# A change to a kernel

A Trainium2 kernel in raw Bass. Each change is traced through the code before it is run; then its result is given, and at the end why.

## The inputs

The reference program's inputs, by name, type and shape:

~~~text
x: float32 [16, 128, 128]
ctx_1024: float32 [16, 128, 128]
g_xattn: float32 [2]
g_ffn: float32 [2]
L0_xattn_w_q: float32 [128, 128]
L0_xattn_b_q: float32 [128]
L0_xattn_w_k: float32 [128, 128]
L0_xattn_b_k: float32 [128]
L0_xattn_w_v: float32 [128, 128]
L0_xattn_b_v: float32 [128]
L0_xattn_w_o: float32 [128, 128]
L0_xattn_b_o: float32 [128]
L0_ffn_gate_w: float32 [128, 64]
L0_ffn_shared_gate_w: float32 [128, 1]
L0_ffn_shared_gate_up_w: float32 [128, 512]
L0_ffn_shared_down_w: float32 [256, 128]
L0_ffn_expert_gate_up_w: float32 [64, 128, 128]
L0_ffn_expert_down_w: float32 [64, 64, 128]
L1_xattn_Wq: float32 [128, 128]
L1_xattn_bq: float32 [128]
L1_xattn_Wk: float32 [128, 128]
L1_xattn_bk: float32 [128]
L1_xattn_Wv: float32 [128, 128]
L1_xattn_bv: float32 [128]
L1_xattn_Wo: float32 [128, 128]
L1_xattn_bo: float32 [128]
L1_ffn_W: float32 [128, 128]
L1_ffn_b: float32 [128]
L1_ffn_V_r: float32 [128, 32]
L1_ffn_C: float32 [128, 32]
~~~

## The kernel

This version passes the check below. Parts that the changes do not touch are left out, as marked.

~~~python
from contextlib import ExitStack
import numpy as np
import concourse.bass as bass
from concourse import mybir
F32 = mybir.dt.float32
F16 = mybir.dt.float16
BF16 = mybir.dt.bfloat16
I32 = mybir.dt.int32
I16 = mybir.dt.int16
ALU = mybir.AluOpType
ACT = mybir.ActivationFunctionType
AXX = mybir.AxisListType.X
P = 128
NB = 16
D = 128
# ... lines 16 to 20 left out
EXPERTS, TOPK, CAP = 64, 8, 64
FE = 64
FS = 256
SLOTS = EXPERTS * CAP
EG = 16
NG = EXPERTS // EG
DIG = 8
# ... lines 28 to 34 stand in the diff
    p = np.arange(P)
    c[:, C_ID:C_ID + P] = np.eye(P)
    c[:, C_TRI:C_TRI + P] = p[:, None] < p[None, :]
# ... lines 38 to 44 stand in the diff
def program(nc, x, ctx, consts, wqkvo, bcol, brow, gates, gate_w, sgu, sdown, egu, edown,
            ffn_wt, ffn_vt, ffn_ct, out):
    with ExitStack() as es:
        def sb(name, shape, dt=F32):
            return es.enter_context(nc.sbuf_tensor(name, shape, dt))
        def sem(name):
            return es.enter_context(nc.semaphore(name))
        bank = [es.enter_context(nc.psum_tensor(f"bank{i}", [P, 512], F32)) for i in range(8)]
        table = nc.dram_tensor("token_table", (T + 1, ROW), F32).ap()
        parts = nc.dram_tensor("expert_parts", (T * TOPK, D), F32).ap()
        X = sb("X", [P, NB, D])
        CON = sb("CON", [P, NCONST])
        W = sb("W", [P, 2, 4, D])
        BC = sb("BC", [P, 2, 3])
        WV = [W[:, layer, 2, :] for layer in range(2)]
        WV_slots = [bass.AP(v.tensor, v.offset + 16, [v.ap[0], [32, J], [-16, 2], [1, 16]]) for v in WV]
        NBO = 3 * D
# ... lines 62 to 72 left out
        DIGS = sb("DIGS", [P, NG, DIG, EG], I16)
        ident = CON[:, C_ID:C_ID + P]
# ... lines 75 to 77 left out
        HL = sb("HL", [P, 2, 2, P], F16)
        SEL = sb("SEL", [P, 2, 2, G, P], F16)
        QS = sb("QS", [P, 2, G, P], F16)
        STORE_A = sb("STORE_A", [P, 2048])
        STORE_B = sb("STORE_B", [P, 2048])
        KS = sb("KS", [P, 2, G, P], F16)
        VM = sb("VM", [P, 2, G, D])
        VM_p = VM[:, :, :, :].rearrange("p b g d -> p b (g d)")
        VM_blocks = [bass.AP(v.tensor, v.offset, [v.ap[0], [32, J], [D + DH, G], [1, DH]]) for v in (VM_p[:, 0, :], VM_p[:, 1, :])]
        NM = sb("NM", [P, G, J], BF16)
# ... lines 88 to 90 left out
        CT_den = bass.AP(CT_v.tensor, CT_v.offset - 16, [CT_v.ap[0], [64, 4], [48, 2], [1, 2]])
# ... lines 92 to 95 left out
        MV = sb("MV", [P, NB, 2])
        MV_now = sb("MV_now", [P, 2])
        RS3 = sb("RS3", [P, NB, 1])
        RS = RS3[:, :, 0]
        VE = sb("VE", [P, NB])
        TB = sb("TB", [P, NB, ROW])
        XNT = sb("XNT", [P, T])
        GW = sb("GW", [P, EXPERTS + 1])
        SGU = sb("SGU", [P, 2 * FS])
        SD = sb("SD", [P, 2, D])
        EGU = sb("EGU", [P, EXPERTS, 2 * FE])
        ED = sb("ED", [P, EXPERTS // 2, D])
        ROUTE = sb("ROUTE", [P, 4, NB, EXPERTS])
        LG = ROUTE[:, 0, :, :]
        LM = sb("LM", [P, NB, EXPERTS])
        MASK = sb("MASK", [P, NB, EXPERTS], BF16)
        POS = ROUTE[:, 1, :, :]
        COUNT = ROUTE[:, 2, :, :]
        SLOT3 = ROUTE[:, 3, :, :].rearrange("p n e -> p (n e)").bitcast(I16).rearrange("p (w n e) -> p w n e", w=2, n=NB)
        SLOT, HI = SLOT3[:, 0, :, :], SLOT3[:, 1, :, :]
        LOW = sb("LOW", [P, NB, EXPERTS], I16)
        TOP = sb("TOP", [P, NB, 8])
        SUMS = sb("SUMS", [P, NB])
# ... lines 119 to 135 stand in the diff
        SH = sb("SH", [P, 4, D])
        PART = YS[:, 0:4 * TOPK, :].rearrange("p (b k) d -> p b (k d)", b=4)
        HALF = H1[:, :]
        QUARTER = TG[:, 0:256]
        YSUM = sb("YSUM", [P, 2, D])
        STATS_T = sb("STATS_T", [P, 2, 6])
        MV_T = sb("MV_T", [P, 2, 2])
        VAR_T = sb("VAR_T", [P, 2, 1])
        RS_T = sb("RS_T", [P, 2, 1])
        minus_half = sb("minus_half", [P, NB])
        FIRST = sb("FIRST", [1, 1])
        NTOP = sb("NTOP", [P, NB])
        TOPX = sb("TOPX", [P, NB, TOPK])
        ZERO = PART[:, 0, :]
        WF = sb("WF", [P, D])
        FWT = sb("FWT", [P, D])
        FVC = sb("FVC", [32, 2, D])
        zrow = sb("zrow", [1, ROW])
        OT = EGU[:, 0:NB, :].rearrange("p (m n) d -> p m n d", m=4)
        ld_con, ld_w, ld_b, ld_moe, ld_ffn = (sem(n) for n in ("ld_con", "ld_w", "ld_b", "ld_moe", "ld_ffn"))
        ld_shared = sem("ld_shared")
        ld_x = [sem(f"ld_x{m}") for m in range(4)]
        ld_w0, sel_zero, vm_zero, sel_set = sem("ld_w0"), sem("sel_zero"), sem("vm_zero"), sem("sel_set")
        cx_in = [sem("cx_in0"), sem("cx_in1")]
        const_set, dve_set, bias_mm, bias_set = sem("const_set"), sem("dve_set"), sem("bias_mm"), sem("bias_set")
        gates_done = sem("gates_done")
        max_mm, max_got, score_mm, exp_done, pv_mm = (sem(n) for n in ("max_mm", "max_got", "score_mm", "exp_done", "pv_mm"))
        xn_done, tr_mm, xc_done = sem("xn_done"), sem("tr_mm"), sem("xc_done")
        qk_mm, hi_done, split_done = sem("qk_mm"), sem("hi_done"), sem("split_done")
        qs_mm, q_stacked = sem("qs_mm"), sem("q_stacked")
        ks_mm, k_stacked = sem("ks_mm"), sem("k_stacked")
        v_mm, v_done = sem("v_mm"), sem("v_done")
        recip_done, ctx_done, o_mm, x_done, stat_done, mv_done = (
            sem(n) for n in ("recip_done", "ctx_done", "o_mm", "x_done", "stat_done", "mv_done"))
        ctx_turned, ctx_scaled = sem("ctx_turned"), sem("ctx_scaled")
        aggr_done = sem("aggr_done")
        zero_set, zero_st = sem("zero_set"), sem("zero_st")
        e_var, e_rs, e_xn, e_tr, e_xt = (sem(n) for n in ("e_var", "e_rs", "e_xn", "e_tr", "e_xt"))
        m_lg, m_lgc, m_top, m_exp, m_step, m_mask, m_less, m_inv = (
            sem(n) for n in ("m_lg", "m_lgc", "m_top", "m_exp", "m_step", "m_mask", "m_less", "m_inv"))
# ... lines 176 to 184 stand in the diff
        p_first, p_step, p_sum, p_x, p_stat, p_aggr, p_var, p_rs = (
            sem(n) for n in ("p_first", "p_step", "p_sum", "p_x", "p_stat", "p_aggr", "p_var", "p_rs"))
        f_mm, f_x = sem("f_mm"), sem("f_x")
        f_st = sem("f_st")
        x_v = x.rearrange("(n p) d -> p n d", p=P)
        ctx_v = ctx.rearrange("(n p) d -> n p d", p=P)
        out_v = out.rearrange("(m n p) d -> m p n d", p=P, n=4)
        parts_z = parts.rearrange("(b a r) d -> b a (r d)", b=NB, a=P)
        egu_v = egu.rearrange("(b e) h f -> b h e f", b=NB)
        edown_v = edown.rearrange("(b k u) i h -> b (u i) k h", b=NB, u=2)
        parts_v = parts.rearrange("(n p k) d -> n p (k d)", p=P, k=TOPK)
        def wait(eng, semaphore, value):
            if isinstance(value, int) and value <= 0:
                return
            eng.wait_ge(semaphore, value)
# ... lines 200 to 210 left out
        def _(sp):
            sp.dma_start(X[:, 0:4, :], x_v[:, 0:4, :]).then_inc(ld_x[0], 16)
            sp.dma_start(CON[:, :], consts).then_inc(ld_con, 16)
            def ctx_tile(i, p, B, last):
                wait(sp, tr_mm, B - 1)
                b = i * 2 + p
                sp.dma_start(CXB[:, p, :], ctx_v[b, :, :]).then_inc(cx_in[p], 16)
            for p in range(2):
                ctx_tile(0, p, p, False)
            for m in range(1, 4):
                sp.dma_start(X[:, 4 * m:4 * m + 4, :], x_v[:, 4 * m:4 * m + 4, :]).then_inc(ld_x[m], 16)
            sp.dma_start(GW[:, :], gate_w).then_inc(ld_shared, 16)
            sp.dma_start(SGU[:, :], sgu).then_inc(ld_shared, 16)
            sp.dma_start(SD[:, :, :], sdown.rearrange("(c p) d -> p c d", p=P)).then_inc(ld_shared, 16)
            sp.wait_ge(zero_set, 2)
            sp.dma_start(table[0:1, :], zrow[:, :]).then_inc(zero_st, 16)
            def later_loads(b):
                ne, nk = EXPERTS // NB, EXPERTS // 2 // NB
                sp.dma_start(EGU[:, bass.ds(b * ne, ne), :], egu_v[b, :, :, :]).then_inc(ld_moe, 16)
                sp.dma_start(ED[:, bass.ds(b * nk, nk), :], edown_v[b, :, :, :]).then_inc(ld_moe, 16)
                sp.dma_start(parts_z[b, :, :], ZERO).then_inc(zero_st, 16)
            for b in range(2):
                later_loads(b)
            with sp.Fori(1, NB // 2) as i:
                for p in range(2):
# ... lines 236 to 238 left out
            sp.wait_ge(e_xn, 5)
            sp.dma_start(rows_v[:, :, 0:D], TB[:, :, 0:D]).then_inc(m_tabw, 16)
            sp.wait_ge(m_w, 1)
            sp.wait_ge(m_dest, 1)
            sp.dma_start(rows_v[:, :, D:ROW], TB[:, :, D:ROW]).then_inc(m_tabw, 16)
            for p in range(2):
                ctx_tile(0, p, NB + p, False)
            sp.wait_ge(y_st, 16 * CH)
            def parts_tile(i, p, n):
                sp.dma_start(PART[:, p, :], parts_v[i * 2 + p, :, :]).then_inc(p_in[p], 16)
            for n in range(4):
                sp.dma_start(PART[:, n, :], parts_v[n, :, :]).then_inc(p_in[n], 16)
# ... lines 251 to 262 left out
            for m in range(4):
                sp.wait_ge(f_x, m + 1)
                sp.dma_start(out_v[m], OT[:, m, :, :]).then_inc(f_st, 16)
            sp.wait_ge(f_st, 64)
        @block.gpsimd
        def _(pool):
# ... lines 269 to 271 left out
            pool.memset(ones_b[:, :], 1.0).then_inc(const_set, 1)
# ... lines 273 to 278 left out
                row = 16 * (s < 2) + s % 2
                pool.memset(ones[:, :, :, row:row + 1], 1.0).then_inc(vm_zero, 1)
            pool.wait_ge(p_rs, 1)
# ... lines 282 to 288 stand in the diff
            rsqrt_of_variances(2, 4, 8)
            rsqrt_of_variances(3, 8, NB)
            rsqrt_of_variances(4, 0, 12)
# ... lines 292 to 294 left out
            pool.tensor_tensor(TB[:, :, D + EXPERTS:ROW], COUNT[:, :, :],
                               CON[:, C_TOK8:C_TOK8 + NB].rearrange("p (n o) -> p n o", o=1).to_broadcast([P, NB, EXPERTS]),
                               ALU.add).then_inc(m_dest, 1)
            pool.wait_ge(m_exp, 4)
            pool.wait_ge(m_inv, 1)
            pool.tensor_tensor(TB[:, :, D:D + EXPERTS], LM[:, :, :],
                               SUMS[:, :].rearrange("p (n o) -> p n o", o=1).to_broadcast([P, NB, EXPERTS]),
                               ALU.mult).then_inc(m_w, 1)
            pool.wait_ge(zero_st, 16 * (NB + 1))
            pool.wait_ge(m_tabw, 32)
            for g in range(NG):
                pool.wait_ge(m_idx, 1)
# ... lines 307 to 313 stand in the diff
                    c = g * DIG + s
                    pool.wait_ge(g_ys, 2 * g + s // 4 + 1)
                    pool.indirect_dma_start(parts[:, :], bass.IndirectOffsetOnAxis(ap=DST[:, c:c + 1], axis=0),
                                            YS[:, c, :], None, bounds_check=T * TOPK - 1,
                                            oob_is_err=False).then_inc(y_st, 16)
            def tile_sum(p, n, arrived):
                pool.wait_ge(p_in[p], arrived)
                wait(pool, p_sum, n - 2)
                pool.tensor_tensor(HALF[:, :], PART[:, p, 0:512], PART[:, p, 512:1024], ALU.add).then_inc(p_step, 1)
                pool.wait_ge(p_step, n * 2 - 3)
                pool.tensor_tensor(QUARTER[:, :], HALF[:, 0:256], HALF[:, 256:512], ALU.add).then_inc(p_step, 1)
                pool.wait_ge(p_step, n * 2 - 2)
                wait(pool, p_x, n - 1)
                pool.tensor_tensor(YSUM[:, p % 2, :], QUARTER[:, 0:128], QUARTER[:, 128:256], ALU.add).then_inc(p_sum, 1)
# ... lines 328 to 348 left out
        def _(pe):
# ... lines 350 to 363 left out
            def qk_project(layer, p, B):
                wait(pe, xc_done, B + 1)
                for which in range(2):
                    mm = pe.matmul(bank[7][:, which * D:(which + 1) * D], W[:, layer, which, :],
                                   XC[:, p, which * D:(which + 1) * D], start=True, stop=True)
                mm.then_inc(qk_mm, 1)
            def stack(which, done, o):
                for g in range(G):
                    for part in range(2):
                        mm = pe.matmul(bank[o][:, g * P:(g + 1) * P], SEL[:, which, part, g, :], HL[:, which, part, :],
# ... lines 374 to 387 left out
            def first_max_pass(B):
                wait(pe, q_stacked, B + 1)
                wait(pe, k_stacked, B + 1)
                for c in range(J):
                    for g in range(2):
                        mm = max_matmul(0, g, c)
                        if c == J - 1:
                            mm.then_inc(max_mm, 1)
            def max_and_scores(pm, hm, p, h, B):
                wait(pe, max_got, B * 4 + (2 * h + 2))
                wait(pe, exp_done, B * 4 + 2 * h)
                for c in range(J):
                    for u in range(2):
                        mm = max_matmul(pm, 2 * hm + u, c)
# ... lines 402 to 411 left out
            def subtract_max(p, h, B):
                for g in (2 * h, 2 * h + 1):
                    t = bank[2 + g % 2]
                    for c in range(J):
                        mm = pe.matmul(t[:, c * P:(c + 1) * P], NM[:, g, c:c + 1].to_broadcast([P, P]), negid_b[:, :],
                                       start=False, stop=(c == J - 1), skip_group_check=True)
                    mm.then_inc(score_mm, 1)
            def weighted(p, h, B):
# ... lines 420 to 423 left out
                for g in (2 * h, 2 * h + 1):
                    r, slot = g // 2, (g + 2) % G
                    for j in range(J):
                        mm = pe.matmul(bank[6][32 * j:32 * j + 32, r * P:(r + 1) * P], VM[:, p, slot, 32 * j:32 * j + 32],
# ... lines 428 to 434 left out
            def transposed_tiles(layer, m):
                pe.wait_ge(e_xn, 5 * layer + m + 1)
                wait(pe, e_xt, 4 * layer + m)
                for n in range(4):
                    if 4 * m + n == NB - 1:
                        pe.wait_ge(e_xn, 5 * layer + 5)
                    mm = pe.transpose(bank[4][:, n * P:(n + 1) * P], TB[:, 4 * m + n, 0:D], ident)
                mm.then_inc(e_tr, 1)
            def logits(m):
                pe.wait_ge(ld_shared, 48)
                pe.wait_ge(e_xt, m + 1)
                for n in range(4):
                    t = 4 * m + n
                    mm = pe.matmul(bank[m][:, n * 65:(n + 1) * 65], XNT[:, t * P:(t + 1) * P], GW[:, :],
                                   start=True, stop=True)
                mm.then_inc(m_lg, 1)
            def last_products(m):
                pe.wait_ge(e_xt, 4 + m + 1)
                for n in range(4):
# ... lines 454 to 456 left out
                    mm = pe.matmul(bank[m][:, n * P:(n + 1) * P], ones_b[:, :], B3[:, 2 * D:NBO],
# ... lines 458 to 460 left out
            def attention(layer):
# ... lines 462 to 480 left out
                def step(i, p, B, last):
# ... lines 482 to 484 left out
                    for h in range(2):
# ... lines 486 to 512 left out
                        else:
# ... lines 514 to 526 left out
                            if b == 1 and layer == 0:
                                pe.wait_ge(const_set, 4)
# ... lines 529 to 531 left out
                        elif b != 0:
# ... lines 533 to 535 left out
                o_project(layer, 0, B0 + NB - 2)
                next_products[layer](2)
                o_project(layer, 1, B0 + NB - 1)
# ... lines 539 to 545 stand in the diff
                for n in range(4):
                    for c in range(2):
                        mm = pe.matmul(bank[4][:, n * P:(n + 1) * P], HS[:, c, n * P:(n + 1) * P], SD[:, c, :],
                                       start=(c == 0), stop=(c == 1))
                mm.then_inc(h_dn, 1)
# ... lines 551 to 554 left out
            for t in range(7):
                pe.matmul(bank[6][:, (t + 1) * 64:512], ones_b[:, :], MASK[:, t:t + 1, :].to_broadcast([P, 7 - t, 64]),
# ... lines 557 to 560 left out
            for t in range(8):
                pe.matmul(bank[7][:, :], ones_b[:, :], MASK[:, t:t + 1, :].to_broadcast([P, 8, 64]),
                          start=(t == 0), stop=False)
            logits(3)
            def token_numbers(t):
                pe.wait_ge(m_hot, t + 1)
                for g in range(NG):
                    mm = pe.matmul(bank[5][:, g * P:(g + 1) * P], HOT[:, 0, t, g, :, :],
                                   HOT[:, 1, t, g, :, :], start=(t == 0 and g == 0),
                                   stop=(t == NB - 1), skip_group_check=True)
                return mm
# ... lines 572 to 575 left out
            for t in range(8, 15):
                pe.matmul(bank[7][:, (t - 7) * 64:512], ones_b[:, :], MASK[:, t:t + 1, :].to_broadcast([P, 15 - t, 64]),
                          start=False, stop=False)
            pe.matmul(bank[7][:, :], tri_b[:, :], chosen, start=False, stop=False)
            pe.matmul(bank[7][:, :], off_b[:, :], chosen, start=False, stop=True).then_inc(m_pos, 1)
# ... lines 581 to 625 stand in the diff
            shared_up(0, 1)
            pe.wait_ge(h_act, 1)
            shared_up(1, 0)
            shared_down(0)
            pe.wait_ge(h_sh, 1)
            shared_up(1, 1)
            shared_down(1)
# ... lines 633 to 655 stand in the diff
            pe.wait_ge(h_act, 5)
            shared_down(2)
            shared_up(3, 0)
# ... lines 659 to 665 stand in the diff
            last_products(3)
        @block.scalar
        def _(act):
            act.dma_start(W[:, 0, :, :], wqkvo[:, 0, :, :]).then_inc(ld_w0, 16)
            act.dma_start(BC[:, :, :], bcol).then_inc(ld_w0, 16)
            act.wait_ge(const_set, 1)
            act.activation(FIRST[:, :], ones_b[0:1, 0:1], ACT.Tanh)
            act.dma_start(W[:, 1, :, :], wqkvo[:, 1, :, :]).then_inc(ld_w, 16)
            act.dma_start(GT[:, :], gates.rearrange("(a n) -> a n", a=1).to_broadcast([P, 4])).then_inc(ld_b, 16)
            act.dma_start(BR[:, :], brow.rearrange("(a n) -> a n", a=1).to_broadcast([P, NBO])).then_inc(ld_b, 16)
# ... lines 676 to 678 left out
            def transposed(p, B, o=4):
                wait(act, tr_mm, B + 1)
                wait(act, v_mm, B - 1)
                act.activation(XC[:, p, :], bank[o][:, 0:2 * D], ACT.Copy).then_inc(xc_done, 1)
# ... lines 683 to 762 left out
            def logit_exponentials(m):
                act.wait_ge(m_top, m + 1)
                for t in range(4 * m, 4 * m + 4):
                    ins = act.activation(LM[:, t, :], LG[:, t, :], ACT.Exp, bias=NTOP[:, t:t + 1])
                ins.then_inc(m_exp, 1)
# ... lines 768 to 773 left out
            act.activation(SG[:, :], SG[:, :], ACT.Tanh, scale=0.5).then_inc(m_less, 1)
            for t in range(NB):
# ... lines 776 to 780 left out
                act.wait_ge(m_raw, t + 1)
                act.activation(HOT[:, 1, t, :, :, :], HOT[:, 1, t, :, :, :], ACT.Copy,
                               scale=CON[:, C_TOK + t:C_TOK + t + 1]).then_inc(m_hot, 1)
# ... lines 784 to 821 stand in the diff
            shared_tanh(3, 1)
            attention(1)
            transposed_tiles(1, 3)
        @block.vector
        def _(dve):
            def variances(lo, hi):
                dve.tensor_scalar(VE[:, lo:hi], MV[:, lo:hi, 1], EPS, None, ALU.add).then_inc(e_var, 1)
            def normalised(layer, i, p, B):
                wait(dve, tr_mm, B - 1)
                b = i * 2 + p
                if layer == 0:
                    mean, scale = MV[:, b, 0:1], RS3[:, b, :]
                else:
                    dve.wait_ge(p_rs, B + (2 - NB))
                    mean, scale = MV_T[:, p, 0:1], RS_T[:, p, :]
                dve.tensor_scalar(XN[:, p, :], X[:, b, :], mean, scale, ALU.subtract, ALU.mult).then_inc(xn_done, 1)
# ... lines 838 to 851 left out
            def tile_variance_out(p, n):
                dve.wait_ge(p_aggr, n + 1)
                dve.tensor_scalar(VAR_T[:, p, :], MV_T[:, p, 1:2], EPS, None, ALU.add).then_inc(p_var, 1)
# ... lines 855 to 868 left out
            for p in range(2):
                normalised(0, 0, p, p)
            dve.wait_ge(ld_con, 16)
# ... lines 872 to 879 stand in the diff
                for t in range(2):
                    for which, term in ((0, 2 * t + part), (1, 2 * part + t)):
# ... lines 882 to 887 stand in the diff
                dve.tensor_tensor(WF[:, :], bank[6][:, 2 * D:3 * D], FWT[:, :], ALU.add).then_inc(bias_set, 1)
                dve.tensor_tensor(BR[:, 0:2 * D], bank[6][:, 0:2 * D], BR[:, 0:2 * D], ALU.add).then_inc(bias_set, 1)
            def bias_high_part():
                dve.wait_ge(bias_set, 2)
                dve.tensor_copy(BR_part[:, 0, :], BR[:, :]).then_inc(dve_set, 1)
                dve.wait_ge(dve_set, 3)
                dve.tensor_tensor(BR_rest[:, :], BR[:, :], BR_part[:, 0, :], ALU.subtract).then_inc(dve_set, 1)
            def bias_middle_part():
                dve.wait_ge(dve_set, 4)
                dve.tensor_copy(BR_part[:, 1, :], BR_rest[:, :]).then_inc(dve_set, 1)
            def bias_low_part():
                dve.wait_ge(dve_set, 5)
                dve.tensor_tensor(BR[:, :], BR_rest[:, :], BR_part[:, 1, :], ALU.subtract).then_inc(dve_set, 1)
            def bias_rows():
                dve.wait_ge(const_set, 4)
                dve.tensor_copy(B3[0:1, 0:NBO], BR_part[0:1, 0, :])
                dve.tensor_copy(B3[32:33, 0:NBO], BR_part[32:33, 1, :])
                dve.wait_ge(dve_set, 6)
# ... lines 906 to 911 left out
            def low_parts(layer, B):
                wait(dve, hi_done, B + 1)
                for which in range(2):
                    ins = dve.scalar_tensor_tensor(out=HL[:, which, 1, :], in0=bank[7][:, which * D:(which + 1) * D],
# ... lines 916 to 950 left out
            def link(ins):
                routing_steps[0] += 1
                ins.then_inc(m_step, 1)
                dve.wait_ge(m_step, routing_steps[0])
            def next_tiles(layer, m):
                dve.wait_ge(e_rs, 3 * layer + max(m - 2, 0) + 4)
                for t in range(4 * m, 4 * m + 4) if m < 3 else range(12, NB - 1) if m == 3 else range(NB - 1, NB):
                    ins = dve.tensor_scalar(TB[:, t, 0:D], X[:, t, :], MV[:, t, 0:1], RS[:, t:t + 1],
                                            ALU.subtract, ALU.mult)
                ins.then_inc(e_xn, 1)
            def best(m):
                c = slice(4 * m, 4 * m + 4)
                dve.wait_ge(m_lgc, m + 1)
                for t in range(4 * m, 4 * m + 4):
                    ins = dve.max(TOP[:, t, :], LG[:, t, :])
                link(ins)
                for t in range(4 * m, 4 * m + 4):
                    ins = dve.match_replace(POS[:, t, :], TOP[:, t, :], LG[:, t, :], -3.0e38)
# ... lines 969 to 1134 left out
            def one_hots(t):
                for w, digit in ((0, HI), (1, LOW)):
                    of_tile = digit[:, t, :].rearrange("p (g o e) -> p g o e", g=NG, o=1)
                    ins = dve.tensor_tensor(HOT[:, w, t, :, :, :], of_tile.to_broadcast([P, NG, DIG, EG]),
                                            DIGS[:, :, :, :], ALU.is_equal)
                ins.then_inc(m_raw, 1)
# ... lines 1141 to 1147 left out
            dve.tensor_tensor_scan(COUNT[:, :, :].rearrange(flat), MASK[:, :, :].rearrange(flat),
                                   MASK[:, :, :].rearrange(flat), 0.0, ALU.add, ALU.bypass).then_inc(m_scan, 1)
            dve.wait_ge(m_less, 1)
            dve.tensor_tensor(TOPX[:, :, :], TOP[:, :, :], TOP[:, :, 0:1].to_broadcast([P, NB, TOPK]),
                              ALU.subtract).then_inc(m_less, 1)
            slots(1)
            for t in range(8, NB):
                one_hots(t)
                if t == 9:
                    dve.wait_ge(m_less, 3)
                    link(dve.tensor_reduce(SUMS[:, :], TOPX[:, :, :], AXX, ALU.add))
                    link(dve.reciprocal(SUMS[:, :], SUMS[:, :]))
# ... lines 1160 to 1178 stand in the diff
                dve.tensor_tensor(SH[:, :, :], bank[4][:, :].rearrange("p (n d) -> p n d", n=4),
                                  SG[:, 4 * m:4 * m + 4].rearrange("p (n o) -> p n o", o=1).to_broadcast([P, 4, D]),
                                  ALU.mult).then_inc(h_sh, 1)
                dve.wait_ge(h_sh, m + 1)
# ... lines 1183 to 1229 stand in the diff
            shared_hidden(3, 0)
            shared_hidden(3, 1)
            shared_out(3)
            attention(1)
            last_out(2)
            last_out(3)
def kernel(x, ctx_1024, g_xattn, g_ffn, L0_xattn_w_q, L0_xattn_b_q, L0_xattn_w_k, L0_xattn_b_k, L0_xattn_w_v,
# ... lines 1237 to 1242 left out
    a = np.asarray
# ... lines 1244 to 1274 left out
~~~

## The check

Each version is built for the chip and then run in the instruction-level simulator with its race detector on. The run must end, and the outputs must be finite and agree with the reference within bounds. A version can fail by a data race, a semaphore race, a deadlock, NaN or inf, wrong values, a read of memory that it has not written, or a refusal by the build. The simulator fills memory that was never written with NaN and refuses most reads of bytes that still belong to an earlier tile. The race detector takes semaphore waits and drains, with what follows from them, as order. Queue order serves between TensorE's matmuls and transposes, except in the row-tile case below; on another engine it does not order a compute instruction's write after an earlier compute instruction's read, whatever the distance. It also counts as data races, when nothing orders them, two engines on one PSUM bank and 32-partition quadrant, reads included; two matmuls from different row tiles of one tiling mode into one bank and quadrant; and two Pool instructions in which different Q7 cores both read or both write the same 16 partitions, the cores being counted from each operand's start partition. A wait on an engine's compute instruction covers its earlier compute instructions. Most reads of SBUF or PSUM bytes last written under another tensor's name are refused, padding included.

## Change 1, to the kernel above

~~~diff
--- before.py
+++ after.py
@@ -28,7 +28,7 @@
 CH = NG * DIG
 ROW = 256
 EPS = 1e-5
-C_ID, C_TRI, C_QUAD, C_OWN, C_DIG, C_TOK, C_TOK8 = 0, 128, 256, 260, 276, 284, 300
+C_ID, C_TRI, C_QUAD, C_OWN, C_HIGH, C_TOK, C_TOK8 = 0, 128, 256, 260, 276, 284, 300
 NCONST = 316
 def shape_constants():
     c = np.zeros((P, NCONST), np.float32)
@@ -38,7 +38,7 @@
     for j in range(J):
         c[:, C_QUAD + j] = p // 32 == j
     c[:, C_OWN:C_OWN + EG] = p[:, None] % EG == np.arange(EG)[None, :]
-    c[:, C_DIG:C_DIG + DIG] = np.arange(DIG)
+    c[:, C_HIGH:C_HIGH + DIG] = p[:, None] // EG == np.arange(DIG)[None, :]
     c[:, C_TOK:C_TOK + NB] = p[:, None] + P * np.arange(NB)[None, :] + 1
     c[:, C_TOK8:C_TOK8 + NB] = TOPK * (p[:, None] + P * np.arange(NB)[None, :]) - TOPK * np.arange(NB)[None, :] - 1
     return c
@@ -119,17 +119,15 @@
         SG = sb("SG", [P, NB])
         HOT = BIG[:, :].bitcast(F16).rearrange("p (w n g s e) -> p w n g s e", w=2, n=NB, g=NG, s=DIG)
         GA = BIG[:, :].rearrange("p (c r) -> p c r", r=ROW)
-        IDX = sb("IDX", [P, NG, DIG, EG])
-        IDF = sb("IDF", [P, CH])
+        IDX = sb("IDX", [P, NG, DIG, EG], F16)
+        SPREAD = sb("SPREAD", [P, 200], F16)
         IDI = sb("IDI", [P, CH], I32)
-        OWNP = sb("OWNP", [P, DIG, 2, EG])
         WD = sb("WD", [P, CH, 2])
         DST = sb("DST", [P, CH], I32)
-        XG = STORE_A[:, :].rearrange("p (b s n) -> p b s n", b=2, s=DIG)
+        XG = STORE_A[:, :].rearrange("p (b n) -> p b n", b=2)
         TG = sb("TG", [P, 512])
         H1 = sb("H1", [P, 512])
-        AH = sb("AH", [P, EG // 2, 2, CAP])
-        YT = sb("YT", [P, DIG, DIG, EG // 2, 2])
+        AH = sb("AH", [P, 2, 4, 2, CAP])
         YS = ROUTE[:, :, :, :].rearrange("p a n e -> p (a n e)").rearrange("p (c d) -> p c d", d=D)
         TS_ = STORE_B[:, 0:1024].rearrange("p (c n) -> p c n", c=2)
         HS = STORE_B[:, 1024:2048].rearrange("p (c n) -> p c n", c=2)
@@ -176,9 +174,11 @@
         m_scan, m_w, m_dest, m_raw, m_slot = sem("m_scan"), sem("m_w"), sem("m_dest"), sem("m_raw"), sem("m_slot")
         m_pos, m_hot, m_ids, m_idx = sem("m_pos"), sem("m_hot"), sem("m_ids"), sem("m_idx")
         m_tab, m_tabw = sem("m_tab"), sem("m_tabw")
-        g_in = [sem(f"g_in{g}") for g in range(NG)]
-        g_tr, g_xt, g_up, g_tanh, g_h1, g_act, g_dn, g_yt, g_bk, g_ys, g_wd, g_own = (
-            sem(n) for n in ("g_tr", "g_xt", "g_up", "g_tanh", "g_h1", "g_act", "g_dn", "g_yt", "g_bk", "g_ys", "g_wd", "g_own"))
+        spread_zero, spread_set, m_own, m_ids_slots = (
+            sem(n) for n in ("spread_zero", "spread_set", "m_own", "m_ids_slots"))
+        g_in = [sem(f"g_in{q}") for q in range(2 * NG)]
+        g_tr, g_xt, g_gate, g_up, g_tanh, g_h1, g_act, g_dn, g_ys, g_wd = (
+            sem(n) for n in ("g_tr", "g_xt", "g_gate", "g_up", "g_tanh", "g_h1", "g_act", "g_dn", "g_ys", "g_wd"))
         y_st = sem("y_st")
         h_mm, h_tanh, h_h1, h_act, h_dn, h_sh, h_x = (sem(n) for n in ("h_mm", "h_tanh", "h_h1", "h_act", "h_dn", "h_sh", "h_x"))
         p_in = [sem(f"p_in{b}") for b in range(4)]
@@ -282,7 +282,8 @@
             rsqrt_of_variances(1, 0, 4)
             pool.memset(B3[:, :], 0.0).then_inc(const_set, 1)
             pool.memset(zrow[:, :], float(T * TOPK)).then_inc(const_set, 1)
-            pool.memset(AH[:, :, :, :], 0.0).then_inc(const_set, 1)
+            pool.memset(AH[:, :, :, :, :], 0.0).then_inc(const_set, 1)
+            pool.memset(SPREAD[:, :], 0.0).then_inc(spread_zero, 1)
             pool.memset(ZERO, 0.0).then_inc(zero_set, 1)
             pool.wait_ge(const_set, 4)
             pool.memset(zrow[:, 0:D + EXPERTS], 0.0).then_inc(zero_set, 1)
@@ -307,7 +308,7 @@
                 for s in range(DIG):
                     c = g * DIG + s
                     pool.indirect_dma_start(GA[:, c, :], None, table[:, :],
-                                            bass.IndirectOffsetOnAxis(ap=IDI[:, c:c + 1], axis=0)).then_inc(g_in[g], 16)
+                                            bass.IndirectOffsetOnAxis(ap=IDI[:, c:c + 1], axis=0)).then_inc(g_in[c // 4], 16)
             for g in range(NG):
                 pool.wait_ge(g_wd, g + 1)
                 for s in range(DIG):
@@ -539,7 +540,7 @@
             attention(0)
             def shared_up(m, c):
                 for w in range(2):
-                    pe.matmul(bank[4 * c + w][:, :], SGU[:, (2 * w + c) * P:(2 * w + c + 1) * P],
+                    pe.matmul(bank[(0 if m < 2 else 2, 4)[c] + w][:, :], SGU[:, (2 * w + c) * P:(2 * w + c + 1) * P],
                               XNT[:, m * 512:(m + 1) * 512], start=True, stop=True).then_inc(h_mm, 1)
             def shared_down(m):
                 pe.wait_ge(h_act, 2 * m + 2)
@@ -581,45 +582,43 @@
             for t in range(4, NB):
                 mm = token_numbers(t)
             mm.then_inc(m_ids, 1)
-            def expert_in(g):
-                pe.wait_ge(g_in[g], 16 * DIG)
-                for h in range(2):
-                    if g == 1:
-                        pe.wait_ge(g_xt, h + 1)
-                    elif g > 1:
-                        pe.wait_ge(g_ys, 2 * (g - 2) + h + 1)
+            def numbers_by_slot():
+                pe.wait_ge(spread_set, 1)
+                pe.wait_ge(m_slot, 2)
+                pe.wait_ge(m_own, 1)
+                pairs = IDX[:, :, :, :].rearrange("p g s (k u) -> p g s k u", u=2)
+                for u in range(2):
+                    for s in range(DIG):
+                        at = 72 - 64 * u - s
+                        mm = pe.matmul(bank[6][:, 0:CH], SPREAD[:, at:at + P], pairs[:, :, s, :, u],
+                                       start=(u == 0 and s == 0), stop=(u == 1 and s == DIG - 1))
+                mm.then_inc(m_ids_slots, 1)
+            def expert_in(q):
+                h = q % 2
+                pe.wait_ge(g_in[q], 64)
+                wait(pe, g_xt, q - 1)
+                for s in range(4):
+                    mm = pe.transpose(bank[6 + h][:, s * P:(s + 1) * P], GA[:, 4 * q + s, 0:D], ident)
+                mm.then_inc(g_tr, 1)
+            def expert_up(q):
+                h = q % 2
+                pe.wait_ge(g_xt, q + 1)
+                wait(pe, g_act, q - 1)
+                for w in range(2):
                     for s in range(4):
-                        mm = pe.transpose(bank[6 + h][:, s * P:(s + 1) * P], GA[:, g * DIG + 4 * h + s, 0:D], ident)
-                    mm.then_inc(g_tr, 1)
-            def expert_up(g):
-                pe.wait_ge(g_xt, 2 * g + 2)
-                wait(pe, g_act, g)
-                for k in range(EG // 2):
-                    for w in range(2):
-                        for u in range(2):
-                            e = 2 * k + u
-                            mm = pe.matmul(bank[2 + w][64 * u:64 * u + 64, k * CAP:(k + 1) * CAP],
-                                           EGU[:, EG * g + e, w * FE:(w + 1) * FE],
-                                           XG[:, g % 2, :, :].rearrange("p s (a e) -> p s a e", e=EG)[:, :, :, e],
-                                           start=True, stop=True)
-                mm.then_inc(g_up, 1)
-            def expert_down(g):
-                pe.wait_ge(g_act, g + 1)
-                wait(pe, g_yt, g)
-                for k in range(EG // 2):
-                    mm = pe.matmul(bank[k // 4][:, k % 4 * P:(k % 4 + 1) * P], ED[:, g * (EG // 2) + k, :],
-                                   AH[:, k, :, :], start=True, stop=True)
+                        k = 4 * q + s
+                        mm = pe.matmul(bank[2 + 2 * w + h][:, s * P:(s + 1) * P], EGU[:, 2 * k:2 * k + 2, w * FE:(w + 1) * FE],
+                                       XG[:, h, s * P:(s + 1) * P], start=True, stop=True)
+                    mm.then_inc((g_gate, g_up)[w], 1)
+            def expert_down(q):
+                h = q % 2
+                pe.wait_ge(g_act, q + 1)
+                wait(pe, g_ys, q - 1)
+                for s in range(4):
+                    mm = pe.matmul(bank[h][:, s * P:(s + 1) * P], AH[:, h, s, :, :], ED[:, 4 * q + s, :],
+                                   start=True, stop=True)
                 mm.then_inc(g_dn, 1)
-            def expert_back(g):
-                pe.wait_ge(g_yt, g + 1)
-                pe.wait_ge(g_xt, (4, 6, 8, 8)[g])
-                for h in range(2):
-                    if g == 3:
-                        pe.wait_ge(g_ys, 4 + h + 1)
-                    for s in range(4):
-                        mm = pe.transpose(bank[6 + h][:, s * P:(s + 1) * P],
-                                          YT[:, 4 * h + s, :, :, :].rearrange("p a k u -> p (a k u)"), ident)
-                    mm.then_inc(g_bk, 1)
+            numbers_by_slot()
             pe.wait_ge(m_lgc, 4)
             shared_up(0, 0)
             pe.wait_ge(m_idx, 1)
@@ -633,23 +632,17 @@
             pe.wait_ge(m_slot, 2)
             pe.wait_ge(ld_moe, 32 * NB)
             expert_in(0)
-            expert_up(0)
             expert_in(1)
-            pe.wait_ge(h_act, 3)
-            expert_down(0)
-            expert_up(1)
-            expert_back(0)
-            expert_in(2)
-            expert_down(1)
-            expert_up(2)
-            expert_back(1)
-            expert_in(3)
-            expert_down(2)
-            expert_up(3)
-            expert_back(2)
-            expert_down(3)
-            expert_back(3)
-            pe.wait_ge(g_yt, NG)
+            pe.wait_ge(h_act, 4)
+            pe.wait_ge(h_sh, 2)
+            for q in range(2 * NG):
+                expert_up(q)
+                if q > 0:
+                    expert_down(q - 1)
+                if q + 2 < 2 * NG:
+                    expert_in(q + 2)
+            expert_down(2 * NG - 1)
+            pe.wait_ge(g_act, 2 * NG)
             shared_up(2, 0)
             pe.wait_ge(h_sh, 2)
             shared_up(2, 1)
@@ -659,7 +652,6 @@
             pe.wait_ge(h_sh, 3)
             shared_up(3, 1)
             shared_down(3)
-            pe.wait_ge(g_xt, 2 * NG)
             pe.wait_ge(g_ys, 2 * NG)
             attention(1)
             transposed_tiles(1, 3)
@@ -784,38 +776,24 @@
             def shared_tanh(m, c):
                 act.wait_ge(h_mm, 4 * m + 2 * c + 1)
                 wait(act, h_h1, 2 * (m - 1) + c + 1)
-                act.activation(TS_[:, c, :], bank[4 * c][:, :], ACT.Tanh, scale=0.5).then_inc(h_tanh, 1)
-            def expert_in(g):
-                for h in range(2):
-                    act.wait_ge(g_tr, 2 * g + h + 1)
-                    wait(act, g_up, g - 1)
-                    act.activation(XG[:, g % 2, 4 * h:4 * h + 4, :],
-                                   bank[6 + h][:, :].rearrange("p (s n) -> p s n", s=4), ACT.Copy).then_inc(g_xt, 1)
-            def expert_tanh(g):
-                act.wait_ge(g_up, g + 1)
-                wait(act, g_h1, g)
-                act.activation(TG[:, :], bank[2][:, :], ACT.Tanh, scale=0.5).then_inc(g_tanh, 1)
-            def expert_out(g):
-                act.wait_ge(g_dn, g + 1)
-                wait(act, g_bk, 2 * g)
-                for b in range(2):
-                    ins = act.activation(YT[:, :, :, :, :].rearrange("p s a k u -> p (s a) k u")[:, :, 4 * b:4 * b + 4, :],
-                                         bank[b][:, :].rearrange("p (k u n) -> p n k u", k=4, u=2), ACT.Copy)
-                ins.then_inc(g_yt, 1)
+                act.activation(TS_[:, c, :], bank[(0 if m < 2 else 2, 4)[c]][:, :], ACT.Tanh, scale=0.5).then_inc(h_tanh, 1)
+            def expert_in(q):
+                h = q % 2
+                act.wait_ge(g_tr, q + 1)
+                wait(act, g_up, q - 1)
+                act.activation(XG[:, h, 0:512], bank[6 + h][:, :], ACT.Copy).then_inc(g_xt, 1)
+            def expert_tanh(q):
+                act.wait_ge(g_gate, q + 1)
+                wait(act, g_h1, q)
+                act.activation(TG[:, :], bank[2 + q % 2][:, :], ACT.Tanh, scale=0.5).then_inc(g_tanh, 1)
             for m, c in ((0, 0), (0, 1), (1, 0), (1, 1)):
                 shared_tanh(m, c)
             expert_in(0)
-            expert_tanh(0)
             expert_in(1)
-            expert_out(0)
-            expert_tanh(1)
-            expert_in(2)
-            expert_out(1)
-            expert_tanh(2)
-            expert_in(3)
-            expert_out(2)
-            expert_tanh(3)
-            expert_out(3)
+            for q in range(2 * NG):
+                expert_tanh(q)
+                if q + 2 < 2 * NG:
+                    expert_in(q + 2)
             shared_tanh(2, 0)
             shared_tanh(2, 1)
             shared_tanh(3, 0)
@@ -872,8 +850,9 @@
             dve.tensor_scalar(negid_b[:, :], ident, -1.0, None, ALU.mult).then_inc(dve_set, 1)
             dve.tensor_copy(tri_b[:, :], CON[:, C_TRI:C_TRI + P])
             dve.tensor_scalar(off_b[:, :], ident, -float(CAP), None, ALU.mult)
-            dve.tensor_copy(DIGS[:, :, :, :], CON[:, C_DIG:C_DIG + DIG].rearrange("p (g s o) -> p g s o", g=1, o=1)
-                            .to_broadcast([P, NG, DIG, EG])).then_inc(dve_set, 1)
+            for s in range(DIG):
+                ins = dve.memset(DIGS[:, :, s, :], s)
+            ins.then_inc(dve_set, 1)
             dve.wait_ge(sel_zero, 1)
             rows = ident.rearrange("p (g j d) -> p g j d", j=J, g=G)
             for part in range(2):
@@ -882,6 +861,9 @@
                         out_rows = SEL[:, which, part, :, :].rearrange("p g (j t d) -> p g j t d", j=J, t=4)
                         ins = dve.tensor_copy(out_rows[:, :, :, term, :], rows)
             ins.then_inc(sel_set, 1)
+            dve.wait_ge(spread_zero, 1)
+            high = SPREAD[:, 72:72 + DIG * DIG].rearrange("p (h l) -> p h l", l=DIG)[:, :, 0]
+            dve.tensor_copy(high, CON[:, C_HIGH:C_HIGH + DIG]).then_inc(spread_set, 1)
             def output_biases():
                 dve.wait_ge(bias_mm, 1)
                 dve.wait_ge(ld_b, 32)
@@ -1160,19 +1142,20 @@
                     dve.tensor_scalar(SUMS[:, :], SUMS[:, :], TH[:, 2:3], 0.5, ALU.mult, ALU.mult).then_inc(m_inv, 1)
             dve.wait_ge(m_ids, 1)
             own = CON[:, C_OWN:C_OWN + EG]
-            link(dve.tensor_tensor(IDX[:, :, :, :], bank[5][:, :].rearrange("p (g s e) -> p g s e", g=NG, s=DIG),
-                                   own.rearrange("p (o u e) -> p o u e", o=1, u=1).to_broadcast([P, NG, DIG, EG]), ALU.mult))
-            link(dve.tensor_reduce(IDF[:, :].rearrange("p (g s) -> p g s", g=NG), IDX[:, :, :, :], AXX, ALU.add))
-            dve.tensor_copy(IDI[:, :], IDF[:, :]).then_inc(m_idx, 1)
+            dve.tensor_tensor(IDX[:, :, :, :], bank[5][:, :].rearrange("p (g s e) -> p g s e", g=NG, s=DIG),
+                              own.rearrange("p (o u e) -> p o u e", o=1, u=1).to_broadcast([P, NG, DIG, EG]),
+                              ALU.mult).then_inc(m_own, 1)
+            dve.wait_ge(m_ids_slots, 1)
+            dve.tensor_copy(IDI[:, :], bank[6][:, 0:CH]).then_inc(m_idx, 1)
             link(dve.tensor_scalar(SG[:, :], SG[:, :], 0.25, 0.25, ALU.mult, ALU.add))
             def shared_hidden(m, c):
                 dve.wait_ge(h_tanh, 2 * m + c + 1)
                 dve.wait_ge(h_mm, 4 * m + 2 * c + 2)
                 wait(dve, h_dn, m)
-                dve.scalar_tensor_tensor(out=HS[:, c, :], in0=TS_[:, c, :], scalar=1.0, in1=bank[4 * c][:, :],
+                dve.scalar_tensor_tensor(out=HS[:, c, :], in0=TS_[:, c, :], scalar=1.0, in1=bank[(0 if m < 2 else 2, 4)[c]][:, :],
                                          op0=ALU.add, op1=ALU.mult).then_inc(h_h1, 1)
                 dve.wait_ge(h_h1, 2 * m + c + 1)
-                dve.tensor_tensor(HS[:, c, :], HS[:, c, :], bank[4 * c + 1][:, :], ALU.mult).then_inc(h_act, 1)
+                dve.tensor_tensor(HS[:, c, :], HS[:, c, :], bank[(0 if m < 2 else 2, 4)[c] + 1][:, :], ALU.mult).then_inc(h_act, 1)
             def shared_out(m):
                 dve.wait_ge(h_dn, m + 1)
                 wait(dve, h_x, m)
@@ -1183,47 +1166,44 @@
                 dve.scalar_tensor_tensor(out=X[:, 4 * m:4 * m + 4, :], in0=SH[:, :, :], scalar=TH[:, 2:3],
                                          in1=X[:, 4 * m:4 * m + 4, :], op0=ALU.mult, op1=ALU.add).then_inc(h_x, 1)
             def slot_data(g):
-                dve.wait_ge(g_in[g], 16 * DIG)
-                mine = GA[:, g * DIG:(g + 1) * DIG, D:ROW].rearrange("p s (w e) -> p s w e", w=2)[:, :, :, EG * g:EG * g + EG]
-                link(dve.tensor_tensor(OWNP[:, :, :, :], mine,
-                                       own.rearrange("p (o u e) -> p o u e", o=1, u=1).to_broadcast([P, DIG, 2, EG]), ALU.mult))
-                link(dve.tensor_reduce(WD[:, g * DIG:(g + 1) * DIG, :], OWNP[:, :, :, :], AXX, ALU.add))
+                for q in (2 * g, 2 * g + 1):
+                    dve.wait_ge(g_in[q], 64)
+                for u in range(2):
+                    rows = GA[64 * u:64 * u + 64, g * DIG:(g + 1) * DIG, D:ROW]
+                    mine = bass.AP(rows.tensor, rows.offset + 1 * (EG * g + u), [rows.ap[0], [ROW + 2, DIG], [EXPERTS, 2]])
+                    ins = dve.tensor_copy(WD[64 * u:64 * u + 64, g * DIG:(g + 1) * DIG, :], mine)
+                link(ins)
                 dve.tensor_copy(DST[:, g * DIG:(g + 1) * DIG], WD[:, g * DIG:(g + 1) * DIG, 1]).then_inc(g_wd, 1)
-            def expert_hidden(g):
-                dve.wait_ge(g_tanh, g + 1)
-                dve.scalar_tensor_tensor(out=H1[:, :], in0=TG[:, :], scalar=1.0, in1=bank[2][:, :],
+            def expert_hidden(q):
+                h = q % 2
+                dve.wait_ge(g_tanh, q + 1)
+                dve.scalar_tensor_tensor(out=H1[:, :], in0=TG[:, :], scalar=1.0, in1=bank[2 + h][:, :],
                                          op0=ALU.add, op1=ALU.mult).then_inc(g_h1, 1)
-                dve.wait_ge(g_h1, g + 1)
-                wait(dve, g_dn, g)
+                dve.wait_ge(g_h1, q + 1)
+                dve.wait_ge(g_up, q + 1)
+                wait(dve, g_dn, q - 1)
                 for u in range(2):
-                    r = slice(64 * u, 64 * u + 64)
-                    ins = dve.tensor_tensor(AH[r, :, u, :], H1[r, :].rearrange("p (k n) -> p k n", k=EG // 2),
-                                            bank[3][r, :].rearrange("p (k n) -> p k n", k=EG // 2), ALU.mult)
+                    r, c = slice(64 * u, 64 * u + 64), slice(64 * u, 64 * u + CAP)
+                    ins = dve.tensor_tensor(AH[r, h, :, u, :], H1[r, :].rearrange("p (k n) -> p k n", k=4)[:, :, c],
+                                            bank[4 + h][r, :].rearrange("p (k n) -> p k n", k=4)[:, :, c], ALU.mult)
                 ins.then_inc(g_act, 1)
-            def weighted_outputs(g):
-                for h in range(2):
-                    dve.wait_ge(g_bk, 2 * g + h + 1)
-                    c = g * DIG + 4 * h
-                    dve.tensor_tensor(YS[:, c:c + 4, :], bank[6 + h][:, :].rearrange("p (s d) -> p s d", s=4),
-                                      WD[:, c:c + 4, 0:1].to_broadcast([P, 4, D]), ALU.mult).then_inc(g_ys, 1)
+            def weighted_outputs(q):
+                dve.wait_ge(g_dn, q + 1)
+                dve.tensor_tensor(YS[:, 4 * q:4 * q + 4, :], bank[q % 2][:, :].rearrange("p (s d) -> p s d", s=4),
+                                  WD[:, 4 * q:4 * q + 4, 0:1].to_broadcast([P, 4, D]), ALU.mult).then_inc(g_ys, 1)
             shared_hidden(0, 0)
             shared_hidden(0, 1)
             shared_hidden(1, 0)
             shared_out(0)
             shared_hidden(1, 1)
             shared_out(1)
-            slot_data(0)
-            expert_hidden(0)
-            slot_data(1)
-            expert_hidden(1)
-            weighted_outputs(0)
-            slot_data(2)
-            expert_hidden(2)
-            weighted_outputs(1)
-            slot_data(3)
-            expert_hidden(3)
-            weighted_outputs(2)
-            weighted_outputs(3)
+            for q in range(2 * NG):
+                if q % 2 == 0:
+                    slot_data(q // 2)
+                expert_hidden(q)
+                if q > 0:
+                    weighted_outputs(q - 1)
+            weighted_outputs(2 * NG - 1)
             shared_hidden(2, 0)
             shared_hidden(2, 1)
             shared_out(2)
~~~

### Trace

**Step 1. Hunks in order.**
- Constants: C_DIG becomes C_HIGH (`p // 16 == h`), same 8 columns.
- Buffers: IDX becomes F16, SPREAD [P,200] F16 is new, IDF, OWNP and YT go. XG is viewed as [P,2,1024], AH as [P,2,4,2,64].
- Semaphores: spread_zero, spread_set, m_own, m_ids_slots and g_gate are new; g_in has 8 members; g_yt, g_bk and g_own go.
- Pool: memset of SPREAD; gathers increment `g_in[c // 4]`.
- PE: `shared_up` uses banks 2,3 for c=0 when m≥2; new `numbers_by_slot` in bank 6; expert stages per half group q=0..7, up in banks 2..5, down in banks 0,1, no transposes back.
- ACT: copies into XG and tanh into TG per q; `expert_out` is gone.
- DVE: DIGS by memset, SPREAD fill, IDX mask, IDI from bank 6, `slot_data` by diagonal copy, new `expert_hidden`, `weighted_outputs` and their order.

**Step 2. Is the slot mapping right?** `at = 72 - 64 * u - s`, and SPREAD holds ones at 72+8h for partitions 16h..16h+15. Output row m meets a one where m = 64u+8h+s. At u=0, s=0 the last column read is 199, inside 200. At u=0, s=7, m=64 it is column 129, past the last one at 128. At u=1, s=0, m=63 it is 71, below the first. Row 64u+8h+s, column 8g+k therefore receives expert 16g+2k+u only. Numbers reach 2048, exact in F16, and the own mask zeroes the rest before the narrowing. The mapping agrees with `EGU[:, 2*k:2*k+2]` and with ED's `(u i)` rows.

**Step 3. SPREAD startup.** DVE waits `spread_zero`, which Pool raises after `rsqrt_of_variances(1, 0, 4)`. The tiles 0 and 1 normalised earlier on DVE read RS3, so Pool's input has been supplied by then. The lines inside that helper are left out. DVE then increments spread_set, which PE awaits. const_set still receives its four printed increments, since SPREAD has its own semaphore.

**Step 4. Bank 6 before and after the numbers.** PE waits `m_slot` 2 and `m_own` 1; the slot readers are left out, but that wait also stands ahead of the expert transposes. DVE reads bank 6 after m_ids_slots and raises m_idx. `expert_in(0)` needs g_in[0] at 64, whose gathers follow m_idx, so the read precedes the overwrite. Bank 5 is reused by `shared_up(0, 1)` after m_idx, which follows the IDX product.

**Step 5. slot_data.** Start is D+16g+u, steps are 258 over 8 columns and 64 over 2. For g=3, u=1, s=7 the in-row positions are D+63 and D+127, the last element 255. Weight and destination of expert 16g+2s+u are the ones wanted. Both g_in halves are awaited at 64, four DMAs of 16 each. `link(ins)` waits on the second copy and covers the first before DST reads WD.

**Step 6. PSUM reuse in the q loop.** q=0: banks 4,5 and 0,1 are free through `h_act` 4 and `h_sh` 2; banks 2,3 through `m_lgc` 4. q=2: `expert_up` waits g_act 1, so q=0's reads of banks 2 and 4 are over. q=7: it waits g_act 6, freeing banks 3 and 5 from q=5. `expert_down(q)` waits g_ys q-1, the reader of the same bank two trips back. `expert_in(q)` waits g_xt q-1, likewise. After the loop `g_act` 8 frees 2..5 for shared m=2, and `g_ys` 8 frees 0,1 before `attention(1)`. Those waits match every printed reader.

**Step 7. Double buffers.** XG[h]: ACT waits g_up q-1, the product that read it. AH[h]: DVE waits g_dn q-1, the same. TG is single: ACT waits g_h1 q, after the previous reader. These three hold.

**Step 8. H1 is single too. What orders its rewrite?** The write is `dve.scalar_tensor_tensor(out=H1[:, :], ...)`, preceded only by `dve.wait_ge(g_tanh, q + 1)`. The readers are the two `AH[r, h, :, u, :]` products of trip q-1, whose completion is g_act = q. They read H1 on partitions 0..63 and 64..127, so both overlap the full write.

**Step 9. Trip q=1 by hand.** DVE issues slot_data(0), expert_hidden(0), then expert_hidden(1) with nothing between: `q % 2 == 0` fails and `weighted_outputs(0)` follows. The wait is g_tanh ≥ 2. ACT's tanh(1) waits g_gate 2 and g_h1 1. g_h1 1 comes from the first H1 write, before the products. g_gate 2 comes from PE's expert_up(1), which waits g_xt 2 and `wait(pe, g_act, 0)`, which emits nothing. PE's order is up(0), in(2), up(1), down(0); only down(0) waits g_act 1, after up(1). ACT's copy in(2) waits g_tr 3 and g_up 1, depending on gathers and g_xt 1. No path carries g_act 1.

**Step 10. Could an earlier fence cover it?** Before the change slot_data(1) stood between expert_hidden(0) and expert_hidden(1); its link waits on a later DVE instruction covered the AH products. Now even q have slot_data's link. q=3 has only weighted_outputs(1) between; that waits g_dn 2, hence g_act 2, while g_act 3 is needed, and up(3) waits g_act 2. q=5 and 7 repeat it. The Trainium skill, on VectorE, describes a pipeline drain that is a start-to-start gap and not a visibility fence. It demonstrates read-after-write there; for this write after read, the check's own rule says queue order does not serve on DVE.

**Step 11. Remaining places.** Pool's stores wait g_ys 2g+s//4+1 = q+1, the right half group. `weighted_outputs` reads WD after slot_data's link. DIGS memset of I16 with small integers looks legal, and dve_set's count stays. Six more semaphores net are modest.

**Step 12. Weighing.** Arithmetic, mapping and bank rotation hold. The one fault is H1's rewrite in expert_hidden(1), unordered with expert_hidden(0)'s two reads; it follows from the wait graph on every schedule. The values might still come out right, but the detector is expected to report the H1 pair as a data race on SBUF.

Verdict before the run: it fails with a data race (chance of passing: 5 in 100).

### Result

The version was refused by the build.

~~~text
AssertionError: matmul: the stationary operand (lhsT) lowers to [[8192, 128], [128, 2], [1, 64]], which must be a [K, M] pattern with exactly one free dimension (got 3 dims including the partition dim); slice or rearrange lhsT so its free dims merge (the compiler back end: "RHS AP can only have one free dimension")
  line 1252, in kernel: program(nc, out=out, **aps)
  line 349, in program: @block.tensor
  line 639, in _: expert_up(q)
  line 610, in expert_up: mm = pe.matmul(bank[2 + 2 * w + h][:, s * P:(s + 1) * P], EGU[:, 2 * k:2 * k + 2, w * FE:(w + 1) * FE],
~~~

## Trying a fix

The message refuses `lhsT` of the product in `expert_up`. `EGU` is [P, 64, 128], so `EGU[:, 2 * k:2 * k + 2, w * FE:(w + 1) * FE]` steps 128 elements over two experts and 1 over 64 columns. The gap of 64 keeps those dims from merging: [8192, 128], [128, 2], [1, 64]. The change set this off by replacing per-expert products with one per pair. The printed `AH` and `SPREAD` operands do merge.

A repair can give each product one expert's 64 columns and its own 64 output partitions. Splitting here leaves the `EGU` load and `OT` untouched. Covering all 128 slot columns also leaves every word that `TG` reads freshly written.

Separately, steps 8 to 10 already found that `H1` is rewritten without `g_act` at q; that wait goes in too.

~~~diff
--- before.py
+++ after.py
@@ -608,6 +608,8 @@
                     for s in range(4):
                         k = 4 * q + s
-                        mm = pe.matmul(bank[2 + 2 * w + h][:, s * P:(s + 1) * P], EGU[:, 2 * k:2 * k + 2, w * FE:(w + 1) * FE],
-                                       XG[:, h, s * P:(s + 1) * P], start=True, stop=True)
+                        for u in range(2):
+                            mm = pe.matmul(bank[2 + 2 * w + h][64 * u:64 * u + 64, s * P:(s + 1) * P],
+                                           EGU[:, 2 * k + u, w * FE:(w + 1) * FE],
+                                           XG[:, h, s * P:(s + 1) * P], start=True, stop=True)
                     mm.then_inc((g_gate, g_up)[w], 1)
             def expert_down(q):
@@ -1178,4 +1180,5 @@
                 h = q % 2
                 dve.wait_ge(g_tanh, q + 1)
+                wait(dve, g_act, q)
                 dve.scalar_tensor_tensor(out=H1[:, :], in0=TG[:, :], scalar=1.0, in1=bank[2 + h][:, :],
                                          op0=ALU.add, op1=ALU.mult).then_inc(g_h1, 1)
~~~

Each stationary operand is now [K, 64] with one free dim, and the two column halves write disjoint partitions from the same full row tile, as the earlier kernel did. The increment stays on the last product, so `g_gate` and `g_up` keep their counts. The `g_act` wait asks only for products that DVE issued earlier, so it cannot deadlock. The risk is a further refusal, in the diagonal pattern or the moving operand of `numbers_by_slot`, or a startup wait behind left-out lines. Chance of passing: 82 in 100.

The patched version passed the check.

The run confirms that the build takes one expert's columns per product and that the whole patched version meets the check; it was not run on a chip. The patch cures the refusal, but gives up one product per expert pair: 128 up products again, as before the change, not 64. The `g_act` wait restores the order for `H1`; it was not tested alone.

## Why change 1 failed

The rule, one free dimension for `lhsT`, comes from the message, which quotes the compiler back end. Before the change each stationary operand `EGU[:, EG * g + e, w * FE:(w + 1) * FE]` named one expert, one run of 64. `H1` has a rule of its own, the check's: on DVE queue order does not order a write after an earlier read. The link in `slot_data(g + 1)` used to stand between its trips.

On a chip. The build refuses this version, so no program exists and nothing reaches a chip.

The trace in hindsight. Step 2 quoted `EGU[:, 2*k:2*k+2]` for its expert numbers and dropped the slice `w * FE:(w + 1) * FE`. Step 6 followed the banks of that matmul, and step 11 weighed the legality of the `DIGS` memset, but no step worked out the pattern of this `lhsT`.

Step 12 called the `H1` race the one fault, which is false: the build refuses the operand before any simulated event. The race of steps 8 to 10 was never run: of the two versions with the new trips, the one without the wait was refused and the one that builds has it. By the printed waits it stands, because nothing before `expert_hidden(1)`'s write carries `g_act` 1. The patched version has `wait(dve, g_act, q)` ahead of each rewrite. At q = 2, 4 and 6 `slot_data`'s link already gave that order, as step 10 found.

To carry over. When a change widens a matmul's stationary operand from one row to several, write out its steps and counts against the tensor's declared shape. A partial slice of several adjacent columns of each row leaves a gap that keeps the free dimensions from merging into the single one the build requires.
